# Reordered attention loop: scores and attend matmuls interleaved with the output projection on the tensor engine, with the vector engine's per-unit order rearranged to match

A Trainium2 kernel in raw Bass, reviewed for correctness before it was run.

## The reference

~~~python
import numpy as np
import jax
import jax.numpy as jnp
def _softmax(x, axis=-1):
    return jax.nn.softmax(x, axis=axis)
def _gelu(x):
    return jax.nn.gelu(x, approximate=True)
def _silu(x):
    return jax.nn.silu(x)
def _sigmoid(x):
    return jax.nn.sigmoid(x)
def _layernorm(x, axis=-1, eps=1e-05):
    m = jnp.mean(x, axis=axis, keepdims=True)
    v = jnp.var(x, axis=axis, keepdims=True)
    return (x - m) / jnp.sqrt(v + eps)
def _scatter_add(tgt, idx, src, axis=0):
    return tgt.at[idx].add(src)
def _segment_sum(src, seg, n):
    return jax.ops.segment_sum(src, seg, n)
kernel_name = 'mk_decoder_postln_d1_seqx_r8_fc321d'
def setup_inputs(seed: int=0):
    np.random.seed(seed)
    _w = jnp.asarray
    def _rec_inputs():
        import jax
        import jax.numpy as jnp
        _rk = jax.random.key(seed)
        x = 7.22e-05 + 1 * jax.random.normal(jax.random.fold_in(_rk, 1), (8, 128, 512), jnp.float32)
        _lenS = 128 - jax.random.randint(jax.random.fold_in(_rk, 7), (8,), 0, max(1, 128 // 4) + 1, jnp.int32)
        _lenS2 = 128 - jax.random.randint(jax.random.fold_in(_rk, 8), (8,), 0, max(1, 128 // 4) + 1, jnp.int32)
        _ctx_4096P = jax.random.normal(jax.random.fold_in(_rk, 11), (8, 16, 512), jnp.float32)
        _ctx_4096c = jax.random.dirichlet(jax.random.fold_in(_rk, 511), 0.3 * jnp.ones((16,), jnp.float32), (8, 128))
        _ctx_4096t = jnp.einsum('bsk,bkd->bsd', _ctx_4096c, _ctx_4096P)
        _ctx_4096t = _ctx_4096t * jax.lax.rsqrt(jnp.mean(jnp.square(_ctx_4096t)) + 1e-12) * 0.953939
        ctx_4096 = 4.13588e-05 + 0.999923 * (_ctx_4096t + 0.3 * jax.random.normal(jax.random.fold_in(_rk, 611), (8, 128, 512), jnp.float32))
        _validS = jnp.arange(128)[None, :] < _lenS[:, None]
        _validS2 = jnp.arange(128)[None, :] < _lenS2[:, None]
        _causal = jnp.tril(jnp.ones((128, 128), dtype=bool))
        mask_BxSxS2_bk0 = jnp.logical_not(jnp.broadcast_to(_validS2[:, None, :], (8, 128, 128)))
        return (x, ctx_4096, mask_BxSxS2_bk0)
    x, ctx_4096, mask_BxSxS2_bk0 = _rec_inputs()
    def _L0_attn_setup():
        import jax, jax.numpy as jnp
        import numpy as np
        import math
        FACTOR = 1
        key = jax.random.key(seed)
        x = jax.random.normal(key, (8, 64, 512), dtype=jnp.float32)
        return {'x': x}
    _L0_attn_all = _L0_attn_setup()
    _L0_attn_in = {k: v for k, v in _L0_attn_all.items() if k in ()}
    del _L0_attn_all
    def _L0_xattn_setup():
        import jax, jax.numpy as jnp
        import numpy as np
        B, LQ, LK, D, H, DH = (2, 128, 128, 512, 32, 128)
        EPS = 1e-05
        def _rmsnorm(x, weight):
            var = jnp.mean(jnp.square(x), axis=-1, keepdims=True)
            return x * jax.lax.rsqrt(var + EPS) * weight
        key = jax.random.key(seed)
        ks = jax.random.split(key, 8)
        scale = 0.02
        return {'hidden_states': jax.random.normal(ks[0], (B, LQ, D), jnp.float32), 'key_value_states': jax.random.normal(ks[1], (B, LK, D), jnp.float32), 'attention_mask': jax.random.randint(ks[2], (B, LQ, LK), 0, 2) > 0, 'position_bias': jax.random.normal(ks[3], (H, LQ, LK), jnp.float32), 'ln_weight': jnp.ones((D,), jnp.float32), 'w_q': jax.random.normal(ks[4], (H * DH, D), jnp.float32) * scale, 'w_k': jax.random.normal(ks[5], (H * DH, D), jnp.float32) * scale, 'w_v': jax.random.normal(ks[6], (H * DH, D), jnp.float32) * scale, 'w_out': jax.random.normal(ks[7], (D, H * DH), jnp.float32) * scale}
    _L0_xattn_all = _L0_xattn_setup()
    _L0_xattn_in = {k: v for k, v in _L0_xattn_all.items() if k in ('position_bias', 'ln_weight', 'w_q', 'w_k', 'w_v', 'w_out')}
    del _L0_xattn_all
    def _L0_ffn_setup():
        import jax, jax.numpy as jnp
        import numpy as np
        HID, INT, LAT, NE, K = (512, 1024, 256, 8, 2)
        LN_EPS = 1e-05
        def _layernorm(x, gamma, beta):
            mu = jnp.mean(x, axis=-1, keepdims=True)
            var = jnp.var(x, axis=-1, keepdims=True)
            return (x - mu) * jax.lax.rsqrt(var + LN_EPS) * gamma + beta
        key = jax.random.key(seed)
        ks = jax.random.split(key, 8)
        s = lambda d: 1.0 / np.sqrt(d)
        return {'hidden_states': jax.random.normal(ks[0], (4, 256, HID), jnp.float32), 'gate_w': jax.random.normal(ks[1], (HID, NE), jnp.float32) * s(HID), 'up_w': jax.random.normal(ks[2], (HID, INT), jnp.float32) * s(HID), 'down_w': jax.random.normal(ks[3], (INT, HID), jnp.float32) * s(INT), 'fc1_w': jax.random.normal(ks[4], (HID, LAT), jnp.float32) * s(HID), 'fc2_w': jax.random.normal(ks[5], (LAT, HID), jnp.float32) * s(LAT), 'expert_w': jax.random.normal(ks[6], (LAT, LAT), jnp.float32), 'ln_gamma': jnp.ones((HID,), jnp.float32), 'ln_beta': jnp.zeros((HID,), jnp.float32)}
    _L0_ffn_all = _L0_ffn_setup()
    _L0_ffn_in = {k: v for k, v in _L0_ffn_all.items() if k in ('gate_w', 'up_w', 'down_w', 'fc1_w', 'fc2_w', 'expert_w', 'ln_gamma', 'ln_beta')}
    del _L0_ffn_all
    return {'x': x, 'ctx_4096': ctx_4096, 'mask_BxSxS2_bk0': mask_BxSxS2_bk0, 'L0_xattn_position_bias': _L0_xattn_in['position_bias'], 'L0_xattn_ln_weight': _L0_xattn_in['ln_weight'], 'L0_xattn_w_q': _L0_xattn_in['w_q'], 'L0_xattn_w_k': _L0_xattn_in['w_k'], 'L0_xattn_w_v': _L0_xattn_in['w_v'], 'L0_xattn_w_out': _L0_xattn_in['w_out'], 'L0_ffn_gate_w': _L0_ffn_in['gate_w'], 'L0_ffn_up_w': _L0_ffn_in['up_w'], 'L0_ffn_down_w': _L0_ffn_in['down_w'], 'L0_ffn_fc1_w': _L0_ffn_in['fc1_w'], 'L0_ffn_fc2_w': _L0_ffn_in['fc2_w'], 'L0_ffn_expert_w': _L0_ffn_in['expert_w'], 'L0_ffn_ln_gamma': _L0_ffn_in['ln_gamma'], 'L0_ffn_ln_beta': _L0_ffn_in['ln_beta']}
def reference(x, ctx_4096, mask_BxSxS2_bk0, L0_xattn_position_bias, L0_xattn_ln_weight, L0_xattn_w_q, L0_xattn_w_k, L0_xattn_w_v, L0_xattn_w_out, L0_ffn_gate_w, L0_ffn_up_w, L0_ffn_down_w, L0_ffn_fc1_w, L0_ffn_fc2_w, L0_ffn_expert_w, L0_ffn_ln_gamma, L0_ffn_ln_beta):
    import jax
    import jax.numpy as jnp
    def _L0_attn_ref(x):
        import jax, jax.numpy as jnp
        import numpy as np
        import math
        FACTOR = 1
        B, C, L = x.shape
        xh = x[:, None]
        f = jnp.fft.rfft(xh, axis=-1)
        corr = jnp.fft.irfft(f * jnp.conj(f), n=L, axis=-1)
        top_k = int(FACTOR * math.log(L))
        weights, delay = jax.lax.top_k(corr, top_k)
        tmp_corr = jax.nn.softmax(weights, axis=-1)
        init_index = jnp.arange(L)
        idx = (init_index[None, None, None, None, :] + delay[..., None]) % L
        pattern = jnp.take_along_axis(xh[:, :, :, None, :], idx, axis=-1)
        delays_agg = jnp.sum(pattern * tmp_corr[..., None], axis=-2)
        return delays_agg[:, 0]
    def _L0_xattn_ref(hidden_states, key_value_states, attention_mask, position_bias, ln_weight, w_q, w_k, w_v, w_out):
        import jax, jax.numpy as jnp
        import numpy as np
        B, LQ, LK, D, H, DH = (2, 128, 128, 512, 32, 128)
        EPS = 1e-05
        def _rmsnorm(x, weight):
            var = jnp.mean(jnp.square(x), axis=-1, keepdims=True)
            return x * jax.lax.rsqrt(var + EPS) * weight
        x = _rmsnorm(hidden_states, ln_weight)
        b, lq, _ = x.shape
        lk = key_value_states.shape[1]
        h_q = (x @ w_q.T).reshape(b, lq, H, DH)
        h_k = (key_value_states @ w_k.T).reshape(b, lk, H, DH)
        h_v = (key_value_states @ w_v.T).reshape(b, lk, H, DH)
        score = jnp.einsum('bqhd,bkhd->bhqk', h_q, h_k)
        score = score + position_bias[None]
        m = attention_mask[:, None]
        score = jnp.where(m, score, -jnp.inf)
        score = jax.nn.softmax(score, axis=-1)
        score = jnp.where(m, score, 0.0)
        attn = jnp.einsum('bhqk,bkhd->bqhd', score, h_v).reshape(b, lq, H * DH)
        out = attn @ w_out.T
        return hidden_states + out
    def _L0_ffn_ref(hidden_states, gate_w, up_w, down_w, fc1_w, fc2_w, expert_w, ln_gamma, ln_beta):
        import jax, jax.numpy as jnp
        import numpy as np
        HID, INT, LAT, NE, K = (512, 1024, 256, 8, 2)
        LN_EPS = 1e-05
        def _layernorm(x, gamma, beta):
            mu = jnp.mean(x, axis=-1, keepdims=True)
            var = jnp.var(x, axis=-1, keepdims=True)
            return (x - mu) * jax.lax.rsqrt(var + LN_EPS) * gamma + beta
        logits = jnp.einsum('bsh,he->bse', hidden_states, gate_w)
        routing_weights, selected_experts = jax.lax.top_k(logits, K)
        h = jax.nn.relu(jnp.einsum('bsh,hi->bsi', hidden_states, up_w)) ** 2
        shared_out = jnp.einsum('bsi,ih->bsh', h, down_w)
        x_latent = jnp.einsum('bsh,hl->bsl', hidden_states, fc1_w)
        expert_out = jnp.einsum('bsl,lm->bsm', x_latent, expert_w)
        moe_out = expert_out * jnp.sum(routing_weights, axis=-1, keepdims=True)
        routed_out = jnp.einsum('bsl,lh->bsh', moe_out, fc2_w)
        return _layernorm(shared_out + routed_out, ln_gamma, ln_beta)
    x = _layernorm(x + _L0_attn_ref(x), axis=-1)
    x = _layernorm(x + _L0_xattn_ref(x, ctx_4096, mask_BxSxS2_bk0, L0_xattn_position_bias, L0_xattn_ln_weight, L0_xattn_w_q, L0_xattn_w_k, L0_xattn_w_v, L0_xattn_w_out), axis=-1)
    x = _layernorm(x + _L0_ffn_ref(x, L0_ffn_gate_w, L0_ffn_up_w, L0_ffn_down_w, L0_ffn_fc1_w, L0_ffn_fc2_w, L0_ffn_expert_w, L0_ffn_ln_gamma, L0_ffn_ln_beta), axis=-1)
    return x
_drawn_inputs = setup_inputs
def setup_inputs(seed=0):
    import zlib
    import numpy as np
    out = dict(_drawn_inputs(seed))
    spreads = {'L0_xattn_ln_weight': (1.0, 0.2),
     'L0_ffn_ln_gamma': (1.0, 0.2),
     'L0_ffn_ln_beta': (0.0, 0.1)}
    factors = {}
    for name, (base, spread) in spreads.items():
        noise = np.random.default_rng([zlib.crc32(name.encode()), seed]).standard_normal(out[name].shape)
        drawn = base * np.exp(spread * noise) if base else spread * noise
        out[name] = jnp.asarray(drawn.astype(out[name].dtype))
    for name, factor in factors.items():
        out[name] = (out[name] * factor).astype(out[name].dtype)
    return out
~~~

## The kernel before

This version passed the check below.

Parts that the change does not touch are left out, as marked.

~~~python
from contextlib import ExitStack
import concourse.bass as bass
from concourse import mybir
import numpy as np
F32 = mybir.dt.float32
F32R = mybir.dt.float32r
U32 = mybir.dt.uint32
U8 = mybir.dt.uint8
ALU = mybir.AluOpType
ACT = mybir.ActivationFunctionType
AX = mybir.AxisListType
P = 128
B = 8
D = 512
DC = D // P
TOK = B * P
HALF = TOK // 2
HB = B // 2
H = 32
PAIRS = H // 2
INT = 1024
IC = INT // P
LAT = 256
LC = LAT // P
NE = 8
LAGS = 6
EPS = 1e-5
FAR = 2.0 ** 100
PIECE = 1024
SLOTS = 4
WARM_UPS = 30
RING = 4
DFT_PIECES = 7
LAST_LAG = D // 2
CTX_PIECES = DC
FFN_PIECES = 11
PC_WV0, PC_QK00, PC_QK01 = CTX_PIECES, CTX_PIECES + 1, CTX_PIECES + 2
LOOP0 = CTX_PIECES + 3
def build(nc, t):
    units = 4 * PAIRS
    with ExitStack() as ctx:
        def sb(name, shape, dt=F32):
            return ctx.enter_context(nc.sbuf_tensor(name, shape, dt))
        def sem(name):
            return ctx.enter_context(nc.semaphore(name))
# ... lines 46 to 91 left out
        psum = ctx.enter_context(nc.psum_tensor("psum", [P, 8, 512], F32))
# ... lines 93 to 99 left out
        LATE = {4 * PAIRS - 3: (banks[0], banks[6]), 4 * PAIRS - 2: (banks[7], banks[1]),
                4 * PAIRS - 1: (banks[0], banks[6])}
        def out_banks(o):
            return LATE.get(o, psO) if isinstance(o, int) else psO
        s_dft_hi = sem("dft_hi")
# ... lines 105 to 220 left out
        s_bias_landed = [sem(f"bias_landed{i}") for i in range(2)]
        def due(count):
            return not isinstance(count, int) or count > 0
        block = ctx.enter_context(nc.Block())
# ... lines 225 to 235 left out
        PC_INV = 4
# ... lines 237 to 247 left out
        def turned(tile):
            return banks[2 - 2 * (tile % 2)].rearrange("p (c n) -> p c n", c=DC)
        def piece_qk(g, hp):
            if isinstance(g, int) and g == 0:
                return (PC_QK00, PC_QK01)[hp]
# ... lines 253 to 272 left out
        def heads_out(i, j):
            return at[i][:, j // 2, j % 2].rearrange("p (b n) -> p b n", b=HB)
        def is_first(g):
            return isinstance(g, int) and g == 0
        def is_last(g):
# ... lines 278 to 280 left out
        BY_VECTOR = (3, 5, 6, 8, 10)
# ... lines 282 to 284 left out
        GX = LC * LAT + DC * NE
# ... lines 286 to 311 left out
        BY_CHUNK = 2
        DOWN_STEPS = BY_CHUNK + HB
# ... lines 314 to 320 left out
        def _(sp):
# ... lines 322 to 342 left out
            for c in range(CTX_PIECES):
                load(DFT_PIECES + c, slot_at(c), t["ctxT"][c])
                if c == 0:
                    sp.dma_start(lnw[:, :], t["ln_w"].partition_broadcast(P)).then_inc(s_lnw_landed, 16)
                    load_rows(1)
            def load_bias(g, hp):
                if due(4 * g - 1 + hp):
                    sp.wait_ge(s_bm_ready, 4 * g - 1 + hp)
                sp.dma_start(bias[:, hp, :], row(t["bias"], 2 * g + hp)).then_inc(s_bias_landed[hp], 16)
            def row(x, i):
                return x[i] if isinstance(i, int) else x[bass.ds(i, 1)].rearrange("o p n -> (o p) n")
# ... lines 354 to 381 left out
        def _(pool):
            g = nc.gpsimd
            g.memset(half_pow[:, :], -0.5).then_inc(s_consts, 1)
            g.iota(rowbase[:, :], [[0, 1]], base=1, channel_multiplier=2 * D,
                   allow_small_or_imprecise_dtypes=True).then_inc(s_consts, 1)
            g.memset(ident[:, :], 0.0).then_inc(s_consts, 1)
            pool.wait_ge(s_consts, 3)
# ... lines 389 to 425 left out
            def bias_and_mask(n, g, j):
                hp, hf = j % 2, j // 2
                pool.wait_ge(s_bias_landed[hp], 16 * (g + 1))
                if due(n):
                    pool.wait_ge(s_scores_sum, n)
# ... lines 431 to 467 left out
            def power(s_eps, s_out, var, mid, dst, tile):
# ... lines 469 to 471 left out
                g.tensor_tensor(dst, mid, half_pow[:, :], ALU.pow).then_inc(s_out, 1)
            def ffn_lo(k):
                if k not in BY_VECTOR:
                    split_low(k)
# ... lines 476 to 521 left out
        def _(act):
# ... lines 523 to 571 left out
            def ctx_hi(c):
                act.wait_ge(s_landed[slot_at(c)], landed_count(c))
                copy_hi(cx[0][:, c], raw[:, slot_at(c)]).then_inc(s_w_hi, 1)
            def weight_hi(dst, slot, count):
                act.wait_ge(s_landed[slot], 16 * count)
# ... lines 577 to 656 left out
            def ffn_hi(k):
                pc = DFT_PIECES + FFN0 + k
                act.wait_ge(s_landed[pc % SLOTS], 16 * (pc // SLOTS + 1))
                if k in UP or k in DOWN[:2]:
                    act.wait_ge(s_k_mm, units)
                if k in UP or k == FC1:
                    act.wait_ge(s_v_mm, units)
                if k == EXPERT or k in DOWN[2:]:
                    act.wait_ge(s_a_mm, units)
                copy_hi(ffn_dst(0, k), ffn_src(k)).then_inc(s_w_hi, 1)
                if k == EXPERT:
                    copy_hi(flat(gate[0]), raw[:, pc % SLOTS, LC * LAT:GX]).then_inc(s_gate_hi, 1)
            def pair_act(g):
                last = is_last(g)
                for j in range(4):
                    n = 4 * g + j
                    if j == 2:
                        k = 0 if last else 2
                        if due(8 * g):
                            act.wait_ge(s_o_mm, 8 * g)
                        weight_hi(flat(wo[0]), slot_of(g, k), rounds(g, k))
                    front = not (last and j == 3)
                    if front:
                        act.wait_ge(s_scores_mm, n + 1)
                        if is_first(g) and j == 1:
                            hi_of(s_k_mm, s_k_hi, n + 2, qk[0][:, 1], psK[:, :])
# ... lines 683 to 685 left out
                    if due(n):
                        act.wait_ge(s_a_mm, n)
                    hi_of(s_t_mm, s_t_hi, n + 1, flat(pt[0]), psT[:, :])
                    if is_first(g) and j == 0:
# ... lines 690 to 698 left out
                    if not (last and j >= 2 or is_first(g) and j == 0):
                        if due(n - (1 if j % 2 else 0)):
                            act.wait_ge(s_a_mm, n - (1 if j % 2 else 0))
                        hi_of(s_v_mm, s_v_hi, n + 3, value_dst(0, j + 2), psV[:, :].rearrange("p (b n) -> p b n", b=2))
                    if j == 1 and not last:
                        act.wait_ge(s_v_mm, 4 * g + 4)
                        weight_hi(flat(wv[0]), slot_of(g, 1), rounds(g, 1))
                    if due(8 * g - 4 + (4 if j >= 2 else 0)):
                        act.wait_ge(s_o_mm, 8 * g - 4 + (4 if j >= 2 else 0))
                    hi_of(s_a_mm, s_a_hi, n + 1, heads_out(0, j), psA[:, :, 0])
                    if is_first(g) and j == 0:
# ... lines 710 to 724 left out
            def x2_hi(tile):
                act.wait_ge(s_x2_mm, tile + 1)
                if tile == 0:
                    act.wait_ge(s_q_mm, units)
                copy_hi(xn[0][:, :, tile_cols(tile)], banks[2 + tile % 2][:, :].rearrange("p (c n) -> p c n", c=DC)
                        ).then_inc(s_x2_hi, 1)
# ... lines 731 to 733 left out
            def up_act(hf, c):
# ... lines 735 to 746 left out
                if n == 0:
                    act.wait_ge(s_o_mm, 2 * units)
                copy_hi(hidden(0, c), bank[:, :]).then_inc(s_up_hi, 1)
            def logits_copy(hf):
                act.wait_ge(s_lg_mm, hf + 1)
                if hf == 0:
                    act.wait_ge(s_a_lo, units)
                else:
                    act.wait_ge(s_lg_turned, hf)
# ... lines 756 to 810 left out
        def _(dve):
# ... lines 812 to 872 left out
            def xt_lo(tile):
                dve.wait_ge(s_xt_hi, tile + 1)
                part = slice(tile * P, (tile + 1) * P)
                lo_part(xn[1][:, :, part], turned(tile), xn[0][:, :, part]).then_inc(s_xt_lo, 1)
            def lo_of(s_hi, s_lo, count, dst, src, hi):
                dve.wait_ge(s_hi, count)
                lo_part(dst, src, hi).then_inc(s_lo, 1)
            def value_dst(i, m):
                t0 = 2 * (m % 4)
                return vv[i][:, t0:t0 + 2, :]
            def softmax_in(n):
                dve.wait_ge(s_scores_mm, n + 1)
                dve.wait_ge(s_bm_ready, n + 1)
                if due(4 * n):
                    dve.wait_ge(s_exp_done, 4 * n)
                v.tensor_tensor(scores_sb, psS[:, :, 0], bm, ALU.add).then_inc(s_scores_sum, 1)
                dve.wait_ge(s_scores_sum, n + 1)
                v.tensor_tensor(scores_sb, psS[:, :, 1], scores_sb, ALU.add).then_inc(s_scores_full, 1)
                dve.wait_ge(s_scores_full, n + 1)
                v.tensor_reduce(nmax[:, 0, :], scores_sb, AX.X, ALU.max).then_inc(s_scores_max, 1)
                dve.wait_ge(s_scores_max, n + 1)
                v.tensor_scalar(nmax[:, 1, :], nmax[:, 0, :], -0.5 * FAR, -1.0, ALU.max, ALU.mult
                                ).then_inc(s_max_neg, 1)
            def softmax_out(n):
                dve.wait_ge(s_exp_done, 4 * n + 4)
                v.tensor_scalar(esum[:, 1, :], esum[:, 0, :], 1e-30, None, ALU.max).then_inc(s_sum_clamped, 1)
                dve.wait_ge(s_sum_clamped, n + 1)
                v.reciprocal(esum[:, 2, :], esum[:, 1, :]).then_inc(s_sum_inverse, 1)
                dve.wait_ge(s_sum_inverse, n + 1)
                if due(n):
                    dve.wait_ge(s_t_mm, n)
                v.tensor_tensor(probs, exps, esum[:, 2, :].unsqueeze(2).to_broadcast([P, HB, P]), ALU.mult
                                ).then_inc(s_probs_ready, 1)
            def attended(n, j):
                dve.wait_ge(s_a_hi, n + 1)
                v.tensor_tensor(rest[:, :, :], psA[:, :, 0], heads_out(0, j), ALU.subtract).then_inc(s_a_rest, 1)
                dve.wait_ge(s_a_rest, n + 1)
                v.tensor_tensor(heads_out(1, j), psA[:, :, 1], rest[:, :, :], ALU.add).then_inc(s_a_lo, 1)
            def add_out(o, i, tile):
                dve.wait_ge(s_o_mm, 2 * o + i + 1)
                v.tensor_tensor(acc[:, tile, :], out_banks(o)[i][:, :], acc[:, tile, :], ALU.add).then_inc(s_o_add, 1)
            for p in range(DFT_PIECES):
                dft_lo(p)
# ... lines 916 to 939 left out
            square_lo(1, 3)
            lo_of(s_k_hi, s_k_lo, 1, qk[1][:, 1], psK0[:, :], qk[0][:, 1])
            lo_of(s_v_hi, s_v_lo, 1, value_dst(1, 0), psV[:, :].rearrange("p (b n) -> p b n", b=2), value_dst(0, 0))
            top(4)
            xt_lo(0)
# ... lines 945 to 952 left out
            weights(6)
            lo_of(s_v_hi, s_v_lo, 2, value_dst(1, 1), psV[:, :].rearrange("p (b n) -> p b n", b=2), value_dst(0, 1))
            weights(7)
            other_weights(1)
            lo_of(s_q_hi, s_q_lo, 1, qk[1][:, 0], psQ[:, :], qk[0][:, 0])
            delays_sum(1)
            stats(4)
            stats(5)
            lo_of(s_v_hi, s_v_lo, 3, value_dst(1, 2), psV[:, :].rearrange("p (b n) -> p b n", b=2), value_dst(0, 2))
            softmax_in(0)
            stats(6)
            stats(7)
            softmax_out(0)
            def ffn_lo(k):
                dve.wait_ge(s_w_hi, FFN0 + k + 1)
                lo_part(ffn_dst(1, k), ffn_src(k), ffn_dst(0, k)).then_inc(s_f_lo, 1)
# ... lines 969 to 972 left out
            def y_stats(tile):
                dve.wait_ge(s_o_add, 2 * (units - 4) + tile + 1)
                v.bn_stats(st6[:, tile, :], acc[:, tile, :]).then_inc(s_y_stats_a, 1)
                dve.wait_ge(s_y_stats_a, tile + 1)
                v.bn_aggr(mv[:, tile, :], st6[:, tile, :]).then_inc(s_y_stats_b, 1)
            def x2(tile):
                dve.wait_ge(s_y_rstd, tile + 1)
                v.tensor_scalar(acc[:, tile, :], acc[:, tile, :], mv[:, tile, 0:1], stat[:, tile, 1:2],
                                ALU.subtract, ALU.mult).then_inc(s_x2_ready, 1)
            def pair_dve(g):
                last = is_last(g)
                for j in range(4):
                    n = 4 * g + j
                    front = not (last and j == 3)
                    if front:
                        if is_first(g) and j == 1:
                            lo_of(s_k_hi, s_k_lo, n + 2, qk[1][:, 1], psK[:, :], qk[0][:, 1])
                        lo_of(s_q_hi, s_q_lo, n + 2, qk[1][:, 0], psQ[:, :], qk[0][:, 0])
                        if not (is_first(g) and j == 1):
                            lo_of(s_k_hi, s_k_lo, n + 2, qk[1][:, 1], psK[:, :], qk[0][:, 1])
                    if last and j == 3:
                        y_stats(0)
                    lo_of(s_t_hi, s_t_lo, n + 1, flat(pt[1]), psT[:, :], flat(pt[0]))
                    if last and j == 3:
                        y_stats(1)
                        add_out(n - 2, 0, 2)
                        x2(0)
                        add_out(n - 2, 1, 3)
                        x2(1)
                        y_stats(2)
                    if not (last and j >= 2 or is_first(g) and j == 0):
                        lo_of(s_v_hi, s_v_lo, n + 3, value_dst(1, j + 2), psV[:, :].rearrange("p (b n) -> p b n", b=2),
                              value_dst(0, j + 2))
                    attended(n, j)
                    if is_first(g) and j == 0:
                        xt_lo(4)
                        xt_lo(5)
                    if front:
                        softmax_in(n + 1)
                    if is_first(g) and j == 0:
                        xt_lo(6)
                        xt_lo(7)
                    if not (isinstance(g, int) and g == 0 and j < 2):
                        for i in range(2):
                            if not (last and j == 3):
                                add_out(n - 2, i, (2 * ((j + 2) % 4) + i) % B)
                            if last and j == 2 and i == 0:
                                ffn_lo(UP[3])
                            if front and i == 0:
                                softmax_out(n + 1)
                    elif front:
                        softmax_out(n + 1)
            every_pair(dve, pair_dve)
            def x2_lo(tile):
                dve.wait_ge(s_x2_hi, tile + 1)
                lo_part(xn[1][:, :, tile_cols(tile)], banks[2 + tile % 2][:, :].rearrange("p (c n) -> p c n", c=DC),
                        xn[0][:, :, tile_cols(tile)]).then_inc(s_x2_lo, 1)
            def product_lo(s_hi, s_lo, hf, c, dst):
                dve.wait_ge(s_hi, 2 * hf + c + 1)
                lo_part(dst[1][:, c], banks[2 + c][:, :], dst[0][:, c]).then_inc(s_lo, 1)
            def up_lo(hf, c):
                dve.wait_ge(s_up_hi, IC * hf + c + 1)
                lo_part(hidden(1, c), banks[c % 2][:, :], hidden(0, c)).then_inc(s_up_lo, 1)
            def route(hf):
                dve.wait_ge(s_lg_turned, hf + 1)
                for i in range(HB):
                    v.max(lg8[:, HB * hf + i, :], banks[3][:, i * NE:(i + 1) * NE]).then_inc(s_lg_top, 1)
                dve.wait_ge(s_lg_top, HB * hf + HB)
                for i in range(HB):
                    tile = HB * hf + i
                    v.tensor_tensor(rsum[:, tile, :], lg8[:, tile, 0:1], lg8[:, tile, 1:2], ALU.add
                                    ).then_inc(s_route, 1)
            def u_sum(tile):
                u = flat(smx[:, tile % 4])
                dve.wait_ge(s_r_scaled, tile + 1)
                dve.wait_ge(s_down_mm, DOWN_STEPS * (tile // HB) + BY_CHUNK + tile % HB + 1)
                v.tensor_tensor(u, banks[4 + tile % HB][:, :], u, ALU.add).then_inc(s_u_ready, 1)
                dve.wait_ge(s_u_ready, tile + 1)
                v.bn_stats(st6[:, tile, :], u).then_inc(s_u_stats_a, 1)
                dve.wait_ge(s_u_stats_a, tile + 1)
                v.bn_aggr(mv[:, tile, :], st6[:, tile, :]).then_inc(s_u_stats_b, 1)
            def residual(tile):
                u = flat(smx[:, tile % 4])
# ... lines 1056 to 1072 left out
            for i in range(2):
                add_out(units - 2, i, 4 + i)
            x2_lo(2)
            x2_lo(3)
            for i in range(2):
                add_out(units - 1, i, 6 + i)
            ffn_lo(EXPERT)
            for hf in range(2):
                up_lo(hf, 0)
                if hf == 1:
                    residual(0)
                for c in range(LC):
                    product_lo(s_xl_hi, s_xl_lo, hf, c, [qk[0], qk[1]])
                if hf == 0:
                    for tile in range(HB, B):
                        y_stats(tile)
                    ffn_lo(FC2)
                else:
                    residual(1)
                up_lo(hf, 1)
                for c in range(LC):
                    product_lo(s_ex_hi, s_ex_lo, hf, c, [wo[0], wo[1]])
                if hf == 0:
                    ffn_lo(DOWN[1])
                    for tile in range(HB, B):
                        x2(tile)
                else:
                    residual(2)
                    residual(3)
                up_lo(hf, 2)
                route(hf)
                up_lo(hf, 3)
                if hf == 0:
                    x2_lo(4)
                    x2_lo(5)
                up_lo(hf, 4)
                if hf == 0:
                    x2_lo(6)
                    x2_lo(7)
                    ffn_lo(DOWN[3])
                for c in range(5, IC):
                    up_lo(hf, c)
                for tile in range(HB * hf, HB * hf + HB):
                    u_sum(tile)
                    if hf == 1:
                        residual(tile)
        @block.tensor
        def _(pe):
            mm = nc.tensor.matmul
            def mm3(out, lhs, rhs, first, last):
                mm(out, lhs(0), rhs(1), start=first, stop=False)
                mm(out, lhs(1), rhs(0), start=False, stop=False)
                return mm(out, lhs(0), rhs(0), start=False, stop=last)
            def mm_parts(out, lhs, rhs_both, rhs_hi):
                mm(out, lhs(0), rhs_both, start=True, stop=False)
                return mm(out[:, 1], lhs(1), rhs_hi, start=False, stop=True)
            def dft(hf):
                if hf == 1:
                    pe.wait_ge(s_sq_lo, 4)
                for cc in range(2):
                    pe.wait_ge(s_dft_lo, (2 + 2 * cc) if hf == 0 else (PC_INV + 2 + cc))
                    for j in range(4):
                        for c in (2 * cc, 2 * cc + 1):
                            last = mm3(banks[j][:, :], lambda i: dftC[i][:, c, j * P:(j + 1) * P],
                                       lambda i: dftX(i, hf)[:, c, :], c == 0, c == DC - 1)
                        if cc == 1:
                            last.then_inc(s_dft_mm, 1)
                        if cc == 1 and j == 1 and hf == 1:
                            count_general(0)
            def corr(tile):
                if tile == 0:
                    pe.wait_ge(s_dft_lo, PC_INV + 1)
                if tile == B - 1:
                    pe.wait_ge(s_k_lo, 1)
                if tile == HB:
                    pe.wait_ge(s_stats_a, 1)
                if tile == 4:
                    pe.wait_ge(s_general, 1)
                lt = slice((tile % HB) * P, (tile % HB + 1) * P)
                for j in range(4):
                    if tile % HB == 0:
                        pe.wait_ge(s_sq_lo, tile + j + 1)
                    last = mm3(banks[4 + tile % 4][:, 0:LAST_LAG], lambda i: sq(i)[:, j, lt],
                               lambda i: dftD[i][:, j, :], j == 0, j == 3)
                last.then_inc(s_corr_mm, 1)
            def count_general(hf):
                pe.wait_ge(s_nonzero, hf + 1)
                out = banks[4 + hf][0:1, D - 1:D]
                pe.wait_ge(s_top_val, HB * hf + HB)
                nc.tensor.matmul(out, nonzero[:, hf:hf + 1], ones[:, :], start=True, stop=True).then_inc(s_count_mm, 1)
            def warm_up():
                pe.wait_ge(s_consts, 5)
                for _ in range(WARM_UPS):
                    nc.tensor.transpose(banks[7][:, 0:P], ident[:, :], ident[:, :])
            def transposes(tile):
                pe.wait_ge(s_xn_ready, tile + 1)
                if tile == 0:
                    pe.wait_ge(s_sq_lo, 8)
                elif tile == HB:
                    pe.wait_ge(s_t_lo, 1)
                elif tile == HB + 1:
                    pe.wait_ge(s_q_lo, 2)
                if tile >= 2:
                    pe.wait_ge(s_xt_lo, tile - 1)
# ... lines 1177 to 1180 left out
            def project(which, n, g, j):
                hp, hf = j % 2, j // 2
                if isinstance(g, int):
                    pe.wait_ge(*low_done(piece_qk(g, hp)))
                else:
                    pe.wait_ge(s_w_lo, piece_qk(g, hp))
                if which == 1 and isinstance(n, int) and n == 0:
                    pe.wait_ge(s_w_lo, CTX_PIECES)
                if which == 0 and isinstance(n, int) and n in (0, 2):
                    pe.wait_ge(s_xt_lo, HB if n == 0 else B)
                if isinstance(n, int) and n == 0:
                    pe.wait_ge(*((s_sq_lo, 5), (s_stats_a, 1))[which])
                src = (xn, cx)[which]
                out = psK0 if which == 1 and isinstance(n, int) and n == 0 else (psQ, psK)[which]
                if due(n):
                    pe.wait_ge((s_q_lo, s_k_lo)[which], n)
                if which == 1 and due(2 * n - 7):
                    pe.wait_ge(s_o_add, 2 * n - 7)
                for c in range(DC):
                    last = mm3(out[:, :], lambda i: wqk[i][:, hp, which, c, :],
                               lambda i: src[i][:, c, hf * HALF:(hf + 1) * HALF], c == 0, c == DC - 1)
                last.then_inc((s_q_mm, s_k_mm)[which], 1)
            def values(m, g, first_tile):
                if isinstance(g, int):
                    pe.wait_ge(*low_done(piece_wv(g)))
                else:
                    pe.wait_ge(s_w_lo, piece_wv(g))
                if due(m):
                    pe.wait_ge(s_v_lo, m)
                else:
                    pe.wait_ge(s_sq_lo, 8)
                if due(2 * m - 8):
                    pe.wait_ge(s_o_add, 2 * m - 8)
                for i in range(2):
                    tk = slice((first_tile + i) * P, (first_tile + i + 1) * P)
                    for c in range(DC):
                        last = mm3(psV[:, i * 2 * P:(i + 1) * 2 * P], lambda i_: cx[i_][:, c, tk],
                                   lambda i_: wv[i_][:, c, :], c == 0, c == DC - 1)
                last.then_inc(s_v_mm, 1)
            def scores(n):
                pe.wait_ge(s_q_lo, n + 1)
                pe.wait_ge(s_k_lo, n + 1)
                if due(n):
                    pe.wait_ge(s_scores_full, n)
                else:
                    pe.wait_ge(s_stats_a, HB + 1)
                for b in range(HB):
                    bk = slice(b * P, (b + 1) * P)
                    last = mm_parts(psS[:, b], lambda i: qk[i][:, 0, bk], qk_parts[:, :, 1, bk], qk[0][:, 1, bk])
                last.then_inc(s_scores_mm, 1)
            def turn_probs(n):
                pe.wait_ge(s_probs_ready, n + 1)
                if due(n):
                    pe.wait_ge(s_t_lo, n)
                if isinstance(n, int) and n < 2:
                    pe.wait_ge(s_xt_lo, (HB, B)[n])
                for b in range(HB):
                    last = nc.tensor.transpose(psT[:, b * P:(b + 1) * P], probs[:, b, :], ident[:, :])
                last.then_inc(s_t_mm, 1)
            def attend(n, g, j):
                hp, hf = j % 2, j // 2
                pe.wait_ge(s_t_lo, n + 1)
                if due(4 * g + 2 + 2 * hf):
                    pe.wait_ge(s_v_lo, 4 * g + 2 + 2 * hf)
                if due(n):
                    pe.wait_ge(s_a_lo, n)
                else:
                    pe.wait_ge(s_general, 2)
                for b in range(HB):
                    last = mm_parts(psA[:, b], lambda i: vv[i][:, HB * hf + b, hp * P:(hp + 1) * P],
                                    pt_parts[:, :, b, :], pt[0][:, b, :])
                last.then_inc(s_a_mm, 1)
            def outputs(o, g, first_tile):
                hf = first_tile // HB
                if isinstance(g, int):
                    pe.wait_ge(*low_done(piece_wo(g)))
                else:
                    pe.wait_ge(s_w_lo, piece_wo(g))
                if due(4 * g + 2 + 2 * hf):
                    pe.wait_ge(s_a_lo, 4 * g + 2 + 2 * hf)
                for i in range(2):
                    lt = slice(((first_tile + i) % HB) * P, ((first_tile + i) % HB + 1) * P)
                    if isinstance(o, int) and o in LATE:
                        pe.wait_ge(s_q_lo, units)
                        pe.wait_ge(s_k_lo, units)
                        pe.wait_ge(s_scores_full, units)
                        pe.wait_ge(s_o_add, 2 * (o - 2) + i + 1)
                    else:
                        if i == 0:
                            pe.wait_ge(s_k_lo, min(o + 4, units) if isinstance(o, int) else o + 4)
                        else:
                            pe.wait_ge(s_v_lo, min(o + 5, units) if isinstance(o, int) else o + 5)
                        if isinstance(o, int) and due(2 * (o - 1) + i + 1):
                            pe.wait_ge(s_o_add, 2 * (o - 1) + i + 1)
                    for hp in range(2):
                        last = mm3(out_banks(o)[i][:, :], lambda i_: at[i_][:, hf, hp, lt], lambda i_: wo[i_][:, hp, :],
                                   hp == 0, hp == 1)
                    last.then_inc(s_o_mm, 1)
            warm_up()
            dft(0)
            for tile in range(HB):
                corr(tile)
            dft(1)
            project(1, 0, 0, 0)
            values(0, 0, 0)
            for tile in range(HB - 1):
                corr(HB + tile)
                transposes(tile)
            transposes(HB - 1)
            corr(B - 1)
            values(1, 0, 2)
            project(0, 0, 0, 0)
            count_general(1)
            values(2, 0, 4)
            scores(0)
            def pair_pe(g):
                last = is_last(g)
                for j in range(4):
                    n = 4 * g + j
                    front = not (last and j == 3)
                    if front:
                        for which in ((1, 0) if is_first(g) and j == 1 else (0, 1)):
                            project(which, n + 1, *nxt(g, j))
                    if last and j == 3:
                        outputs(n - 2, g, 2)
                    turn_probs(n)
                    if not (last and j >= 2 or is_first(g) and j == 0):
                        values(n + 2, g + (j >= 2), (2 * j + 4) % B)
                    attend(n, g, j)
                    if is_first(g) and j == 0:
                        transposes(HB)
                        transposes(HB + 1)
                    if front:
                        scores(n + 1)
                    if is_first(g) and j == 0:
                        transposes(HB + 2)
                        transposes(HB + 3)
                    if not (isinstance(g, int) and (g == 0 and j < 2 or last and j == 3)):
                        outputs(n - 2, g - (j < 2), (2 * j + 4) % B)
            every_pair(pe, pair_pe)
            def x2_transposes(tile):
                pe.wait_ge(s_x2_ready, tile + 1)
                if tile == 0:
                    pe.wait_ge(s_t_lo, units)
                    pe.wait_ge(s_v_lo, units)
                    pe.wait_ge(s_o_add, 2 * (units - 3))
                elif tile == HB:
                    pe.wait_ge(s_lg_copied, 1)
                elif tile == HB + 1:
                    pe.wait_ge(s_route, HB)
                elif tile > 1:
                    pe.wait_ge(s_x2_lo, tile - 1)
                for c in range(DC):
                    last = nc.tensor.transpose(banks[2 + tile % 2][:, c * P:(c + 1) * P],
                                               acc[:, tile, c * P:(c + 1) * P], ident[:, :])
                last.then_inc(s_x2_mm, 1)
            def x_latent(hf):
                pe.wait_ge(*low_done(FFN0 + FC1))
                pe.wait_ge(s_x2_lo, HB * hf + HB)
                if hf == 1:
                    pe.wait_ge(s_r_scaled, HB)
                for o in range(LC):
                    for c in range(DC):
                        last = mm3(banks[2 + o][:, :], lambda i: wv[i][:, c, tile_cols(o)],
                                   lambda i: xn[i][:, c, half_cols(hf)], c == 0, c == DC - 1)
                    last.then_inc(s_xl_mm, 1)
            def up(hf, o):
                n = IC * hf + o
                if n == 0:
                    pe.wait_ge(s_q_lo, units)
                    pe.wait_ge(s_k_lo, units)
                    pe.wait_ge(s_o_add, 2 * units)
                    pe.wait_ge(s_x2_lo, HB)
                    for k in UP:
                        pe.wait_ge(*low_done(FFN0 + k))
                if due(n - 1):
                    pe.wait_ge(s_up_lo, n - 1)
                for c in range(DC):
                    last = mm3(banks[o % 2][:, :], lambda i: cx[i][:, c, tile_cols(o)],
                               lambda i: xn[i][:, c, half_cols(hf)], c == 0, c == DC - 1)
                last.then_inc(s_up_mm, 1)
            def expert_out(hf):
                pe.wait_ge(*low_done(FFN0 + EXPERT))
                pe.wait_ge(s_xl_lo, LC * (hf + 1))
                for o in range(LC):
                    for c in range(LC):
                        last = mm3(banks[2 + o][:, :], lambda i: expert[i][:, c, tile_cols(o)],
                                   lambda i: qk[i][:, c, :], c == 0, c == LC - 1)
                    last.then_inc(s_ex_mm, 1)
            def logits(hf):
                pe.wait_ge(s_gate_lo, 1)
                pe.wait_ge(s_ex_lo, LC * (hf + 1))
                for c in range(DC):
                    last = mm3(banks[2][0:NE, :], lambda i: gate[i][:, c, :],
                               lambda i: xn[i][:, c, half_cols(hf)], c == 0, c == DC - 1)
                last.then_inc(s_lg_mm, 1)
            def turn_logits(hf):
# ... lines 1378 to 1382 left out
            def down_part(c, b):
                return mm3(banks[4 + b][:, :], lambda i: hidden(i, c)[:, tile_cols(b)],
                           lambda i: wdown[i][c // 4][:, c % 4, :], c == 0, c == IC - 1)
            def down(hf, c):
                if hf == 0 and c == 0:
                    pe.wait_ge(*low_done(FFN0 + DOWN[0]))
                pe.wait_ge(s_up_lo, IC * hf + c + 1)
                if c == 0 and hf == 0:
                    pe.wait_ge(s_a_lo, units)
                    pe.wait_ge(s_o_add, 2 * units)
                for b in range(HB):
                    if c == 0 and hf == 1:
# ... lines 1395 to 1407 left out
            def routed(hf, b):
# ... lines 1409 to 1412 left out
                if b >= 2:
                    pe.wait_ge(s_r_scaled, tile - 1)
                elif hf == 0:
                    pe.wait_ge(s_x2_lo, B)
                else:
                    pe.wait_ge(s_lg_copied, hf + 1)
                    pe.wait_ge(s_route, B)
                for c in range(LC):
                    last = mm3(banks[2 + b % 2][:, :], lambda i: wo[i][:, c, tile_cols(b)],
                               lambda i: ext[i][:, c, :], c == 0, c == LC - 1)
                last.then_inc(s_r_mm, 1)
            x2_transposes(0)
            x2_transposes(1)
            outputs(units - 2, PAIRS - 1, 4)
            x2_transposes(2)
            x2_transposes(3)
            outputs(units - 1, PAIRS - 1, 6)
            for hf in range(2):
                up(hf, 0)
# ... lines 1432 to 1452 left out
def layouts(i):
# ... lines 1454 to 1463 left out
    inv[D // 2] = np.cos(np.pi * lag) / D
    chunks = lambda m: m.reshape(DC, P, -1).transpose(1, 0, 2)
    two = lambda m: [m[:, 0:2].reshape(P, PIECE), m[:, 2:4].reshape(P, PIECE)]
    C, Dm = chunks(fwd.astype(np.float32)), chunks(inv.astype(np.float32))
    xT = chunks(np.ascontiguousarray(x.reshape(TOK, D).T))
# ... lines 1469 to 1472 left out
    xf = x.reshape(TOK, D)
    by_chunk = lambda w: np.asarray(w).reshape(-1, P, w.shape[1]).transpose(1, 0, 2).reshape(P, -1)
    up = np.asarray(i["L0_ffn_up_w"])
    down = np.asarray(i["L0_ffn_down_w"]).reshape(4, 2, P, D).transpose(0, 2, 1, 3).reshape(4, P, PIECE)
# ... lines 1477 to 1495 left out
def kernel(**inputs):
# ... lines 1497 to 1500 left out
    for name, a in layouts(inputs).items():
        arrays["in_" + name] = np.ascontiguousarray(a)
        t[name] = nc.dram_tensor("in_" + name, a.shape, mybir.dt.from_np(a.dtype), kind="ExternalInput").ap()
    t["out"] = nc.dram_tensor("out", (TOK, D), F32, kind="ExternalOutput").ap()
# ... lines 1505 to 1508 left out
~~~

## The change

The change keeps the tensor engine busier in the steady attention loop. The values projection is split around the transpose of the probabilities. The scores of unit n+1 are computed before unit n is attended, and the six matmuls of each output tile are threaded between the score or attend matmuls so that most neighbouring matmuls go to different PSUM banks. The vector engine now starts the next softmax first, then adds output tile 0, finishes the attended heads and closes the softmax. The first and last units keep special orders, and each accumulation keeps its arithmetic order.

~~~diff
--- before.py
+++ after.py
@@ -1002,27 +1002,30 @@
                         y_stats(2)
                     if not (last and j >= 2 or is_first(g) and j == 0):
                         lo_of(s_v_hi, s_v_lo, n + 3, value_dst(1, j + 2), psV[:, :].rearrange("p (b n) -> p b n", b=2),
                               value_dst(0, j + 2))
-                    attended(n, j)
                     if is_first(g) and j == 0:
+                        attended(n, j)
                         xt_lo(4)
                         xt_lo(5)
-                    if front:
                         softmax_in(n + 1)
-                    if is_first(g) and j == 0:
                         xt_lo(6)
                         xt_lo(7)
-                    if not (isinstance(g, int) and g == 0 and j < 2):
-                        for i in range(2):
-                            if not (last and j == 3):
-                                add_out(n - 2, i, (2 * ((j + 2) % 4) + i) % B)
-                            if last and j == 2 and i == 0:
-                                ffn_lo(UP[3])
-                            if front and i == 0:
-                                softmax_out(n + 1)
-                    elif front:
                         softmax_out(n + 1)
+                    elif is_first(g) and j == 1:
+                        softmax_in(n + 1)
+                        attended(n, j)
+                        softmax_out(n + 1)
+                    elif last and j == 3:
+                        attended(n, j)
+                    else:
+                        softmax_in(n + 1)
+                        add_out(n - 2, 0, (2 * ((j + 2) % 4)) % B)
+                        attended(n, j)
+                        if last and j == 2:
+                            ffn_lo(UP[3])
+                        softmax_out(n + 1)
+                        add_out(n - 2, 1, (2 * ((j + 2) % 4) + 1) % B)
             every_pair(dve, pair_dve)
             def x2_lo(tile):
                 dve.wait_ge(s_x2_hi, tile + 1)
                 lo_part(xn[1][:, :, tile_cols(tile)], banks[2 + tile % 2][:, :].rearrange("p (c n) -> p c n", c=DC),
@@ -1122,11 +1125,8 @@
             def mm3(out, lhs, rhs, first, last):
                 mm(out, lhs(0), rhs(1), start=first, stop=False)
                 mm(out, lhs(1), rhs(0), start=False, stop=False)
                 return mm(out, lhs(0), rhs(0), start=False, stop=last)
-            def mm_parts(out, lhs, rhs_both, rhs_hi):
-                mm(out, lhs(0), rhs_both, start=True, stop=False)
-                return mm(out[:, 1], lhs(1), rhs_hi, start=False, stop=True)
             def dft(hf):
                 if hf == 1:
                     pe.wait_ge(s_sq_lo, 4)
                 for cc in range(2):
@@ -1210,25 +1210,36 @@
                 else:
                     pe.wait_ge(s_sq_lo, 8)
                 if due(2 * m - 8):
                     pe.wait_ge(s_o_add, 2 * m - 8)
-                for i in range(2):
-                    tk = slice((first_tile + i) * P, (first_tile + i + 1) * P)
-                    for c in range(DC):
-                        last = mm3(psV[:, i * 2 * P:(i + 1) * 2 * P], lambda i_: cx[i_][:, c, tk],
-                                   lambda i_: wv[i_][:, c, :], c == 0, c == DC - 1)
-                last.then_inc(s_v_mm, 1)
-            def scores(n):
+                value_tile(first_tile, 0)
+            def value_tile(first_tile, i):
+                tk = slice((first_tile + i) * P, (first_tile + i + 1) * P)
+                for c in range(DC):
+                    last = mm3(psV[:, i * 2 * P:(i + 1) * 2 * P], lambda i_: cx[i_][:, c, tk],
+                               lambda i_: wv[i_][:, c, :], c == 0, c == DC - 1)
+                if i == 1:
+                    last.then_inc(s_v_mm, 1)
+            def score_hi(b):
+                bk = slice(b * P, (b + 1) * P)
+                mm(psS[:, b], qk[0][:, 0, bk], qk_parts[:, :, 1, bk], start=True, stop=False)
+            def score_lo(b):
+                bk = slice(b * P, (b + 1) * P)
+                last = mm(psS[:, b, 1], qk[1][:, 0, bk], qk[0][:, 1, bk], start=False, stop=True)
+                if b == HB - 1:
+                    last.then_inc(s_scores_mm, 1)
+            def scores_ready(n):
                 pe.wait_ge(s_q_lo, n + 1)
                 pe.wait_ge(s_k_lo, n + 1)
                 if due(n):
                     pe.wait_ge(s_scores_full, n)
                 else:
                     pe.wait_ge(s_stats_a, HB + 1)
+            def scores(n):
+                scores_ready(n)
                 for b in range(HB):
-                    bk = slice(b * P, (b + 1) * P)
-                    last = mm_parts(psS[:, b], lambda i: qk[i][:, 0, bk], qk_parts[:, :, 1, bk], qk[0][:, 1, bk])
-                last.then_inc(s_scores_mm, 1)
+                    score_hi(b)
+                    score_lo(b)
             def turn_probs(n):
                 pe.wait_ge(s_probs_ready, n + 1)
                 if due(n):
                     pe.wait_ge(s_t_lo, n)
@@ -1236,88 +1247,153 @@
                     pe.wait_ge(s_xt_lo, (HB, B)[n])
                 for b in range(HB):
                     last = nc.tensor.transpose(psT[:, b * P:(b + 1) * P], probs[:, b, :], ident[:, :])
                 last.then_inc(s_t_mm, 1)
-            def attend(n, g, j):
+            def attend_hi(j, b):
                 hp, hf = j % 2, j // 2
+                mm(psA[:, b], vv[0][:, HB * hf + b, hp * P:(hp + 1) * P], pt_parts[:, :, b, :], start=True, stop=False)
+            def attend_lo(j, b):
+                hp, hf = j % 2, j // 2
+                last = mm(psA[:, b, 1], vv[1][:, HB * hf + b, hp * P:(hp + 1) * P], pt[0][:, b, :],
+                          start=False, stop=True)
+                if b == HB - 1:
+                    last.then_inc(s_a_mm, 1)
+            def attend_ready(n, g, j):
+                hf = j // 2
                 pe.wait_ge(s_t_lo, n + 1)
                 if due(4 * g + 2 + 2 * hf):
                     pe.wait_ge(s_v_lo, 4 * g + 2 + 2 * hf)
                 if due(n):
                     pe.wait_ge(s_a_lo, n)
                 else:
                     pe.wait_ge(s_general, 2)
+            def attend(n, g, j):
+                attend_ready(n, g, j)
                 for b in range(HB):
-                    last = mm_parts(psA[:, b], lambda i: vv[i][:, HB * hf + b, hp * P:(hp + 1) * P],
-                                    pt_parts[:, :, b, :], pt[0][:, b, :])
-                last.then_inc(s_a_mm, 1)
-            def outputs(o, g, first_tile):
+                    attend_hi(j, b)
+                    attend_lo(j, b)
+            def outputs_ready(o, g, first_tile):
                 hf = first_tile // HB
                 if isinstance(g, int):
                     pe.wait_ge(*low_done(piece_wo(g)))
                 else:
                     pe.wait_ge(s_w_lo, piece_wo(g))
                 if due(4 * g + 2 + 2 * hf):
                     pe.wait_ge(s_a_lo, 4 * g + 2 + 2 * hf)
+            def output_bank(o, i):
+                if isinstance(o, int) and o in LATE:
+                    pe.wait_ge(s_q_lo, units)
+                    pe.wait_ge(s_k_lo, units)
+                    pe.wait_ge(s_scores_full, units)
+                    pe.wait_ge(s_o_add, 2 * (o - 2) + i + 1)
+                else:
+                    if i == 0:
+                        pe.wait_ge(s_k_lo, min(o + 4, units) if isinstance(o, int) else o + 4)
+                    else:
+                        pe.wait_ge(s_v_lo, min(o + 5, units) if isinstance(o, int) else o + 5)
+                    if isinstance(o, int) and due(2 * (o - 1) + i + 1):
+                        pe.wait_ge(s_o_add, 2 * (o - 1) + i + 1)
+            def output_term(o, first_tile, i, k):
+                hf, tile, hp = first_tile // HB, (first_tile + i) % HB, k // 3
+                lhs, rhs = ((0, 1), (1, 0), (0, 0))[k % 3]
+                last = mm(out_banks(o)[i][:, :], at[lhs][:, hf, hp, tile * P:(tile + 1) * P], wo[rhs][:, hp, :],
+                          start=k == 0, stop=k == 5)
+                if k == 5:
+                    last.then_inc(s_o_mm, 1)
+            def outputs(o, g, first_tile):
+                outputs_ready(o, g, first_tile)
                 for i in range(2):
-                    lt = slice(((first_tile + i) % HB) * P, ((first_tile + i) % HB + 1) * P)
-                    if isinstance(o, int) and o in LATE:
-                        pe.wait_ge(s_q_lo, units)
-                        pe.wait_ge(s_k_lo, units)
-                        pe.wait_ge(s_scores_full, units)
-                        pe.wait_ge(s_o_add, 2 * (o - 2) + i + 1)
-                    else:
-                        if i == 0:
-                            pe.wait_ge(s_k_lo, min(o + 4, units) if isinstance(o, int) else o + 4)
-                        else:
-                            pe.wait_ge(s_v_lo, min(o + 5, units) if isinstance(o, int) else o + 5)
-                        if isinstance(o, int) and due(2 * (o - 1) + i + 1):
-                            pe.wait_ge(s_o_add, 2 * (o - 1) + i + 1)
-                    for hp in range(2):
-                        last = mm3(out_banks(o)[i][:, :], lambda i_: at[i_][:, hf, hp, lt], lambda i_: wo[i_][:, hp, :],
-                                   hp == 0, hp == 1)
-                    last.then_inc(s_o_mm, 1)
+                    output_bank(o, i)
+                    for k in range(6):
+                        output_term(o, first_tile, i, k)
             warm_up()
             dft(0)
             for tile in range(HB):
                 corr(tile)
             dft(1)
             project(1, 0, 0, 0)
             values(0, 0, 0)
+            value_tile(0, 1)
             for tile in range(HB - 1):
                 corr(HB + tile)
                 transposes(tile)
             transposes(HB - 1)
             corr(B - 1)
             values(1, 0, 2)
+            value_tile(2, 1)
             project(0, 0, 0, 0)
             count_general(1)
             values(2, 0, 4)
+            value_tile(4, 1)
             scores(0)
+            def scores_and_output(n, o, first_tile):
+                scores_ready(n)
+                output_bank(o, 0)
+                score_hi(0)
+                output_term(o, first_tile, 0, 0)
+                score_lo(0)
+                output_term(o, first_tile, 0, 1)
+                score_hi(1)
+                output_term(o, first_tile, 0, 2)
+                score_lo(1)
+                output_term(o, first_tile, 0, 3)
+                score_hi(2)
+                output_term(o, first_tile, 0, 4)
+                score_lo(2)
+                score_hi(3)
+                output_term(o, first_tile, 0, 5)
+                score_lo(3)
+            def attend_and_output(n, g, j, o, first_tile):
+                attend_ready(n, g, j)
+                output_bank(o, 1)
+                attend_hi(j, 0)
+                output_term(o, first_tile, 1, 0)
+                attend_lo(j, 0)
+                output_term(o, first_tile, 1, 1)
+                attend_hi(j, 1)
+                output_term(o, first_tile, 1, 2)
+                attend_lo(j, 1)
+                output_term(o, first_tile, 1, 3)
+                attend_hi(j, 2)
+                output_term(o, first_tile, 1, 4)
+                attend_lo(j, 2)
+                attend_hi(j, 3)
+                output_term(o, first_tile, 1, 5)
+                attend_lo(j, 3)
             def pair_pe(g):
                 last = is_last(g)
                 for j in range(4):
                     n = 4 * g + j
-                    front = not (last and j == 3)
-                    if front:
+                    tile = (2 * j + 4) % B
+                    if not (last and j == 3):
                         for which in ((1, 0) if is_first(g) and j == 1 else (0, 1)):
                             project(which, n + 1, *nxt(g, j))
-                    if last and j == 3:
-                        outputs(n - 2, g, 2)
-                    turn_probs(n)
-                    if not (last and j >= 2 or is_first(g) and j == 0):
-                        values(n + 2, g + (j >= 2), (2 * j + 4) % B)
-                    attend(n, g, j)
                     if is_first(g) and j == 0:
+                        turn_probs(n)
+                        attend(n, g, j)
                         transposes(HB)
                         transposes(HB + 1)
-                    if front:
                         scores(n + 1)
-                    if is_first(g) and j == 0:
                         transposes(HB + 2)
                         transposes(HB + 3)
-                    if not (isinstance(g, int) and (g == 0 and j < 2 or last and j == 3)):
-                        outputs(n - 2, g - (j < 2), (2 * j + 4) % B)
+                    elif last and j == 3:
+                        outputs(n - 2, g, 2)
+                        turn_probs(n)
+                        attend(n, g, j)
+                    else:
+                        if last and j == 2:
+                            turn_probs(n)
+                        else:
+                            values(n + 2, g + (j >= 2), tile)
+                            turn_probs(n)
+                            value_tile(tile, 1)
+                        if is_first(g) and j == 1:
+                            scores(n + 1)
+                            attend(n, g, j)
+                        else:
+                            outputs_ready(n - 2, g - (j < 2), tile)
+                            scores_and_output(n + 1, n - 2, tile)
+                            attend_and_output(n, g, j, n - 2, tile)
             every_pair(pe, pair_pe)
             def x2_transposes(tile):
                 pe.wait_ge(s_x2_ready, tile + 1)
                 if tile == 0:
~~~

## The check

The check is the build for the chip, then a run in the instruction-level simulator with its race detector on. The run must end, and the outputs must be finite and agree with the reference within bounds. The ways it can end:

A. it passes
B. a data race: two accesses to the same memory (SBUF, PSUM or DRAM) that nothing orders, a PSUM bank conflict among them
C. a semaphore race: a wait that different increments can meet, or an increment or clear that is not ordered with a wait and can change what the wait sees
D. deadlock or hang: instructions wait on each other for ever, whether the build finds the cycle, the simulator stops, or the run times out
E. NaN or inf turns up in an output or on the way
F. wrong values: finite, but they differ from the reference by more than the check allows
G. a read of memory that was never written or still holds another tile's data, or an access out of bounds
H. the build refuses the kernel: no space, an operand or instruction that the hardware rules do not allow, or a check of the builder such as low-precision accumulation
I. the chip stops the program with an error

## The review, before the run

The bank map is inferred from the visible waits: Q=0, K=1, T=2, V=3, A=4–5, S=6–7. `psO` is (K, V), because `project` waits for `s_o_add` 2n-7 and `values` for 2m-8.

**PSUM accumulation groups.** A start matmul clears the written-bits of its whole bank in the quadrants it writes, so here, where each of these groups opens with a start on all partitions, interleaving is legal only across banks.
- `scores_and_output` mixes banks 6–7 with bank 1. `attend_and_output` mixes banks 4–5 with bank 3.
- Inside S and A the order stays hi(b), lo(b), hi(b+1). No start falls between a hi and its own lo.
- The two halves of `psV` are separate closed groups, and `turn_probs` between them writes bank 2. Safe.

**PSUM reuse, steady trip n.**
- Output tile 0 into K: `output_bank` waits `s_k_lo` n+2, so K(n+1) is drained. The next K projection waits `s_o_add` 2n-3 = 2(n-2)+1. Safe.
- Output tile 1 into V: it waits `s_v_lo` n+3, and the next `values` waits 2n-2, which is both adds of n-2. Safe.
- S: `scores_ready(n+1)` waits `s_scores_full` n+1. A: `attend_ready` waits `s_a_lo` n. T: `s_t_lo` n. Safe.
- Late banks: keys 61–63 never reach the interleaved path. Trip n=62 issues output 60 in `psO`, with the waits capped at 64. Safe.

**SBUF reuse.**
- `at`: ACT waits `s_o_mm` 8g-4 or 8g before overwriting a half. Outputs in j=2,3 read half 0 while attended units write half 1, and j=0,1 are the reverse. Safe.
- `pt` and `vv`: `s_a_mm` still rises on the last attend matmul, `attend_lo(j, 3)`. `qk`: `s_scores_mm` rises on `score_lo(3)`. Safe.
- `scores_sb`, `exps`, `probs` and `bm` keep explicit waits (`s_exp_done`, `s_t_mm`, `s_scores_sum`). `rest` is indexed like a tensor of its own, so moving `attended` past `softmax_in` should not clobber a softmax buffer.

**Counts.** `s_v_mm` rises once per `values` plus `value_tile(..., 1)`, and all three prologue calls received their second half. Trips with no values (first j=0, last j≥2) match the old condition. `s_o_mm` rises at k==5, twice per output, in order 2o+i+1. The adds keep tile 0 before tile 1. `attended` runs once in every branch.

**Deadlock.**
- Vector order is now `softmax_in(n+1)`, add 0, `attended(n)`, `softmax_out(n+1)`, add 1.
- ACT takes the hi part of A(n) before the exps of n+1, as the old vector order forced.
- The tensor engine reaches `attend(n)` needing only T(n) and V(n+2) lows, which precede `softmax_in` on the vector engine. ACT is therefore released, then `attended`, then the exps.
- `values` before `turn_probs` needs only the end of the previous vector trip and the `wv` low part, which the old order already required before scores.
- Unit 1 in the first pair uses plain scores, then attend, and the vector engine follows the same order.
- `ffn_lo(UP[3])` still follows add 0 and `attended` and precedes `softmax_out`.

**Least trusted place.** `outputs_ready` now stands in front of `scores_ready`. At j=2 the scores of 4g+3 therefore wait for the low part of `wo(g)`, made on the Pool engine in lines not shown. There would be a cycle only if Pool ran `bias_and_mask(4g+4)`, which waits `s_scores_sum` 4g+4, before splitting `wo(g)`. ACT makes the high part at the start of j=2, and the old output 4g was already due at the end of that trip. `bias_and_mask(4g+4)` is first needed a trip later. Splitting `wo(g)` first, or after `bias_and_mask(4g+3)`, is the natural order and causes no cycle.

**Numerics and build.** `output_term` repeats the `mm3` order (0,1), (1,0), (0,0) over both heads, with start at k=0 and stop at k=5. Slices and operands match the old ones. `mm_parts` has no visible remaining caller. Groups open in several banks already existed in `dft`. No new operand kind appears.

Chances: A 0.87, B 0.03, C 0.01, D 0.05, E 0.005, F 0.015, G 0.005, H 0.01, I 0.005.

Forecast: A

## The result

The version passed the check. It also gave the right result on a Trainium2 chip.

## Why

The version passed the check and gave the right result on a chip. The definitions of `psQ`, `psK`, `psT`, `psV`, `psA`, `psS` and `psO` are left out. The map below is read from the waits that guard later users of each bank: Q 0, K 1, T 2, V 3, A 4–5, S 6–7, with `psO` on K and V.

**Accumulation groups.** `psS[:, b]` and `psA[:, b]` are 256 columns wide, so two values of b share a bank. The Trainium skill's page "PSUM — Partial Sum Buffer" says a starting matmul clears the written-bits of the whole bank in the quadrants it writes. `scores_and_output` issues `score_hi(0)`, `score_lo(0)`, `score_hi(1)`, `score_lo(1)` and so on. Every accumulating lo therefore lands before the next start in its bank. The output terms between them go to K's bank, or to V's bank in `attend_and_output`. Had `score_hi(1)` been placed before `score_lo(0)`, on a chip the lo would have overwritten its half of b=0 instead of adding (not run).

**Output tiles in K and V.** With o = n-2, `output_bank(o, 0)` waits for `s_k_lo` n+2, so K of unit n+1 has been read. `output_bank(o, 1)` waits for `s_v_lo` n+3, so the values computed in this trip have been read. The next K projection waits for `s_o_add` 2(n+2)-7 = 2n-3, which is the first add of output n-2. The next `values` waits for 2(n+3)-8 = 2n-2, which is its second add. In code order `value_tile(tile, 1)` comes before `attend_and_output`. In the reverse order the tensor engine would have waited for a count that its own later matmul starts, and hung (not run).

**Counts.** `s_v_mm` now rises only in `value_tile` with i == 1. All three prologue calls and the loop's `values` have that second call. `s_o_mm` rises at `k == 5`, tile 0 before tile 1, as `add_out` expects with 2o+i+1. One missing second half would have left ACT's `hi_of(s_v_mm, ...)` short (not run).

**Cross-engine order.** The tensor engine now issues scores of n+1 before it attends n. The vector engine matches: `softmax_in(n + 1)`, add 0, `attended(n, j)`, `softmax_out(n + 1)`, add 1. `scores_ready(n+1)` needs `s_scores_full` n+1 and `attend_ready` needs `s_a_lo` n. Both come from the vector engine's preceding trip. `output_bank(o, 1)` needs this trip's V low part, which stands before `softmax_in` in vector code. So none of these waits depends on vector work that stands behind it.

**SBUF reuse.** ACT rewrites half 0 of `at` after `s_o_mm` 8g-4 and half 1 after 8g. Those counts end with outputs 4g-3 and 4g-1, the last readers of each half. `s_scores_mm` and `s_a_mm` still sit on the last lo matmul, so ACT's waits before rewriting `qk` and `pt` cover every read.

**Ends of the loop.** The interleaved path in the last pair issues outputs 58, 59 and 60, and `LATE` starts at 61. For output 60 the `min(..., units)` cap lowers the `s_v_lo` wait from 65 to 64; its `s_k_lo` wait is 64 without the cap.

**Numerics.** `output_term` takes the pairs (0,1), (1,0), (0,0) for each head, as `mm3` did, so the accumulation order is unchanged.

**Not settled.** The Pool engine's order of `wo` splitting against `bias_and_mask` is left out; the completed run shows only that it makes no cycle with `outputs_ready`. Whether the interleaving is faster is not shown.

## On a chip

A simulator pass leaves open whether the chip's written-bits and bank accesses behave as simulated; the Trainium skill's page "PSUM — Partial Sum Buffer" says that one group's start clearing another group's bits gives wrong numbers with no error, and that colliding accesses as a rule raise one. Here the reported chip run gave the right result, which speaks for that run and says nothing of other timings.

## The review in hindsight

The forecast was right. The deciding step was the bank check, that inside S and A "No start falls between a hi and its own lo" (the first output term does start there, but in another bank), together with the two counts for the shared output banks, 2n-3 for K and 2n-2 for V. Both follow from printed lines, given the inferred bank map.

The deadlock argument also held, and it drew a real inference from the old code. In the old vector order `attended(n, j)` came before `softmax_in(n + 1)`, so ACT had to take the hi part of A(n) before the exponentials of n+1, although the lines of those exponentials are left out.

One sentence is too short: attending n is said to need "only T(n) and V(n+2) lows". The tensor engine must first pass `outputs_ready`, `scores_ready` and `output_bank`, which add waits on `s_a_lo`, `s_q_lo`, `s_k_lo`, `s_scores_full` and the `wo` low part. The review treats most of these elsewhere, and none changes the outcome. The place it trusted least, the Pool order behind `outputs_ready`, could not be closed from the printed lines, and 0.05 on D was a fair price for it.

## What to carry to other kernels

When matmuls of several accumulation groups are interleaved, list them per PSUM bank and quadrant and check that no start falls between another group's start and its last accumulating matmul in that bank and quadrant. When a step that raised a semaphore once is split in two, find every caller and confirm that the half with the increment is still issued exactly once per call, after the other half. When two engines' orders are changed together, check each wait against the holder's new place in its own code order, and check the first and last trips with real numbers.
